# A change to a kernel

A Trainium2 kernel in raw Bass. Each change is traced through the code before it is run; then its result is given, and at the end why.

## The inputs

From the reference program:

~~~python
kernel_name = 'mk_lm_tower_d1_tok_ids1024_r4_af2e3e'
~~~

The reference program's inputs, by name, type and shape:

~~~text
x: int32 [16, 256]
L0_tok_w: float32 [50257, 256]
L0_attn_cos: float32 [512, 128]
L0_attn_sin: float32 [512, 128]
L0_attn_Wq: float32 [256, 1024]
L0_attn_Wk: float32 [256, 3072]
L0_attn_Wv: float32 [256, 3072]
L0_attn_Wb: float32 [256, 24]
L0_attn_Wa: float32 [256, 8]
L0_attn_A_log: float32 [8]
L0_attn_dt_bias: float32 [8]
L0_attn_conv_q: float32 [1024, 4]
L0_attn_conv_k: float32 [3072, 4]
L0_attn_conv_v: float32 [3072, 4]
L0_attn_Wg: float32 [256, 1024]
L0_attn_rms_weight: float32 [128]
L0_attn_Wo: float32 [1024, 256]
L0_ffn_router_w: float32 [8, 256]
L0_ffn_w1: float32 [8, 256, 1024]
L0_ffn_b1: float32 [8, 1024]
L0_ffn_w2: float32 [8, 1024, 256]
L0_ffn_b2: float32 [8, 256]
~~~

## The kernel

This version passes the check below. Parts that the changes do not touch are left out, as marked.

~~~python
from contextlib import ExitStack
import concourse.bass as bass
from concourse import mybir
ALU = mybir.AluOpType
ACT = mybir.ActivationFunctionType
F32 = mybir.dt.float32
BF16 = mybir.dt.bfloat16
I32 = mybir.dt.int32
AX_X = mybir.AxisListType.X
P = 128
B, T, D = 16, 256, 256
N = B * T
H, HD, NH, CS = 8, 128, 3, 4
KD_ = D // P
E, F = 8, 1024
CAP = -(-3 * N // (2 * E))
C = 32
NC_ = T // C
R = NH * C
CB = B * C
IT = H * NC_
LEVELS = 5
TT = 2 * NH + 1
QT = NH
GATE = TT
G_MIN = -104.0
# ... lines 27 to 36 stand in the diff
          rms_weight, wo, router_w, w1, b1, w2, b2, out):
    with ExitStack() as ctx:
        def sem(name):
            return ctx.enter_context(nc.semaphore(name))
        h_dram = nc.dram_tensor("h_dram", [N, D], F32, kind="Internal").ap()
        o_dram = nc.dram_tensor("o_dram", [H, P, B, T], F32, kind="Internal").ap()
        xe_dram = nc.dram_tensor("xe_dram", [TRASH + N, D], F32, kind="Internal").ap()
        ye_dram = nc.dram_tensor("ye_dram", [TRASH, D], F32, kind="Internal").ap()
        ident = ctx.enter_context(nc.sbuf_tensor("ident", [P, P], F32))
        with ExitStack() as attn:
            def sb(name, shape, dt=F32):
                return attn.enter_context(nc.sbuf_tensor(name, shape, dt))
            t = {}
            t["xnT"] = sb("xnT", [P, KD_, NC_, CB])
            t["glog"] = sb("glog", [C, (IT + 1) * B])
            t["beta"] = sb("beta", [R, IT * B])
            t["neg_eg"] = sb("neg_eg", [R, IT * B])
# ... lines 54 to 63 stand in the diff
            t["eps_rms"] = sb("eps_rms", [P, 1])
            embed(nc, t, ident, x, w_tok, wb, wa, a_log, dt_bias, h_dram, xe_dram, sem)
            attention(nc, t, ident, wq, wk, wv, wg, conv_q, conv_k, conv_v, o_dram, sem)
        k = {"h2": ctx.enter_context(nc.sbuf_tensor("h2", [P, NT, D], F32)),
             "weight": ctx.enter_context(nc.sbuf_tensor("weight", [P, NT], F32)),
             "slot": ctx.enter_context(nc.sbuf_tensor("slot_of", [P, NT], I32))}
        project_and_route(nc, k, ident, wo, rms_weight, router_w, h_dram, o_dram, xe_dram, sem)
        experts(nc, ident, w1, b1, w2, b2, xe_dram, ye_dram, sem)
        combine(nc, k, ye_dram, out, sem)
def embed(nc, t, ident, x, w_tok, wb, wa, a_log, dt_bias, h_dram, xe_dram, sem):
    QN = 4
    QT_ = NT // QN
    with ExitStack() as ctx:
        def sb(name, shape, dt=F32):
            return ctx.enter_context(nc.sbuf_tensor(name, shape, dt))
# ... lines 79 to 99 left out
        pg = ctx.enter_context(nc.psum_tensor("pg", [P, 2, 512], F32))
# ... lines 101 to 124 left out
        def _(sp):
# ... lines 126 to 130 left out
            sp.dma_start(dtb[:, :], dt_bias.unsqueeze(0).to_broadcast([C, H])).then_inc(s_small, 16)
            sp.dma_start(alog[:, :], a_log.unsqueeze(0).to_broadcast([C, H])).then_inc(s_small, 16)
# ... lines 133 to 143 left out
        def _(pool):
            pool.wait_ge(s_ids, 16)
            for j in range(NT):
                pool.indirect_dma_start(rows[:, j, :], None, w_tok,
                                        bass.IndirectOffsetOnAxis(ap=ids[:, j:j + 1], axis=0)
                                        ).then_inc(s_rows[j // QT_], 16)
            cnt = [0]
            def step(ins):
                cnt[0] += 1
                ins.then_inc(s_cst, 1)
                pool.wait_ge(s_cst, cnt[0])
            def sel(ap, pattern, base, cm, op):
                step(pool.affine_select(out=ap, in_=ap, compare_op=op, fill=0.0, base=base,
                                        pattern=pattern, channel_multiplier=cm))
            step(pool.memset(ident[:, :], 1.0))
            sel(ident[:, :], [[-1, P]], 0, 1, ALU.is_equal)
            step(pool.memset(t["tri"][:, :], 1.0))
            sel(t["tri"][:, :], [[1, C]], 0, -1, ALU.is_ge)
# ... lines 162 to 168 stand in the diff
                nb = C // (2 * w)
                sel(lm[:, lev, :], [[0, NH], [-2 * w, nb], [0, w]], -w, 1, ALU.is_ge)
                sel(lm[:, lev, :], [[0, NH], [2 * w, nb], [0, w]], 2 * w - 1, -1, ALU.is_ge)
            step(pool.memset(dm[:, :, 0:NH, :], -1.0))
            step(pool.memset(dm[:, :, NH, :], 1.0))
            step(pool.memset(m0[:, :, :], 0.0))
            for i in range(NH):
                sel(dm[:, i, 0:i + 1, :], [[0, i + 1], [1, C]], 0, -1, ALU.is_gt)
                sel(dm[:, i, i + 1:, :], [[0, NH - i], [1, C]], 0, -1, ALU.is_ge)
                if i < NH - 1:
                    later = m0[:, i, C * (i + 1):]
                    step(pool.memset(later, 1.0))
                    sel(later, [[0, NH - 1 - i], [1, C]], 0, -1, ALU.is_equal)
            pool.drain().then_inc(s_lm, 1)
        @block.vector
        def _(dve):
            done = [0]
            def step(ins):
                done[0] += 1
                ins.then_inc(s_v, 1)
                dve.wait_ge(s_v, done[0])
            dve.memset(zrow[:, :, :], 0.0).then_inc(s_zero, 1)
            step(dve.memset(eps_ln[:, :], LN_EPS))
# ... lines 192 to 203 stand in the diff
                dve.wait_ge(s_rows[q], 16 * QT_)
                step(dve.tensor_reduce(stat[:, 0, qs], rows[:, qs, :], AX_X, ALU.add))
                step(dve.tensor_scalar(stat[:, 0, qs], stat[:, 0, qs], -1.0 / D, None, ALU.mult))
                step(dve.tensor_tensor(xn[:, qs, :], rows[:, qs, :],
                                       stat[:, 0, qs].unsqueeze(2).to_broadcast([P, QT_, D]), ALU.add))
                dve.tensor_scalar(stat[:, 2, qs], stat[:, 0, qs], 0.0, None, ALU.mult).then_inc(s_cent, 1)
                dve.wait_ge(s_sq, q + 1)
                dve.tensor_reduce(stat[:, 1, qs], sq[:, :, :], AX_X, ALU.add).then_inc(s_var, 1)
                dve.wait_ge(s_sd, q + 1)
                step(dve.reciprocal(stat[:, 3, qs], stat[:, 2, qs]))
                dve.tensor_tensor(xn[:, qs, :], xn[:, qs, :],
                                  stat[:, 3, qs].unsqueeze(2).to_broadcast([P, QT_, D]),
                                  ALU.mult).then_inc(s_xn, 1)
            dve.wait_ge(s_gc, NC_)
# ... lines 218 to 224 left out
            step(dve.tensor_tensor(s3[0], gt3[:, :, H * NH:].rearrange("p m h -> p h m"),
                                   dtb[:, :].unsqueeze(2).to_broadcast([C, H, P]), ALU.add))
            step(dve.tensor_scalar(soft[:, 1, :], soft[:, 0, :], -1.0, None, ALU.mult))
            dve.tensor_tensor(soft[:, 1, :], soft[:, 0, :], soft[:, 1, :], ALU.min).then_inc(s_gv, 1)
            dve.wait_ge(s_ga, 2)
            step(dve.tensor_scalar(soft[:, 3, :], soft[:, 2, :], 1.0, None, ALU.add))
            dve.tensor_scalar(soft[:, 4, :], soft[:, 3, :], -1.0, None, ALU.add).then_inc(s_gv, 1)
# ... lines 232 to 235 left out
            step(dve.tensor_tensor(soft[:, 4, :], soft[:, 4, :], soft[:, 2, :], ALU.mult))
            step(dve.tensor_tensor(soft[:, 4, :], soft[:, 4, :], soft[:, 1, :], ALU.add))
            step(dve.scalar_tensor_tensor(out=soft[:, 4, :], in0=soft[:, 0, :], scalar=0.0,
                                          in1=soft[:, 4, :], op0=ALU.max, op1=ALU.add))
            step(dve.tensor_scalar(expa[:, :], expa[:, :], -1.0, None, ALU.mult))
            step(dve.tensor_tensor(s3[4], s3[4], expa[:, :].unsqueeze(2).to_broadcast([C, H, P]),
                                   ALU.mult))
            dve.tensor_scalar(t["glog"][:, 0:n_gl], soft[:, 4, :], G_MIN, None, ALU.max).then_inc(s_gv, 1)
            dve.wait_ge(s_ga, 4)
            step(dve.tensor_scalar(t["beta"][:, :], t["beta"][:, :], 0.5, 0.5, ALU.mult, ALU.add))
            step(dve.reciprocal(t["beta"][:, :], t["beta"][:, :]))
            dve.wait_ge(s_eg, 2)
            step(dve.tensor_scalar(t["neg_eg"][:, :], t["neg_eg"][:, :], -1.0, None, ALU.mult))
# ... lines 249 to 255 left out
        def _(act):
            def evac(m):
                act.wait_ge(s_tr, m + 1)
                k, j4 = m % 2, m // 2
                act.copy(xv[:, k, 0:NC_, 2 * j4:2 * j4 + 2, :].rearrange("p c b t -> p b c t"),
                         pt[:, m % 4, :].rearrange("p (b c t) -> p b c t", b=2, c=NC_)).then_inc(s_xt, 1)
            for q in range(QN):
# ... lines 263 to 266 left out
                act.activation(stat[:, 2, qs], stat[:, 1, qs], ACT.Sqrt, bias=eps_ln[:, :],
# ... lines 268 to 270 left out
            for c in range(NC_):
# ... lines 272 to 274 left out
            act.activation(expa[:, :], alog[:, :], ACT.Exp).then_inc(s_ga, 1)
            act.wait_ge(s_gv, 1)
            act.activation(soft[:, 2, :], soft[:, 1, :], ACT.Exp).then_inc(s_ga, 1)
            act.wait_ge(s_ga, 2)
            act.activation(soft[:, 1, :], soft[:, 2, :], ACT.Ln, bias=one32[:, :]).then_inc(s_ga, 1)
            act.activation(t["beta"][:, :], t["beta"][:, :], ACT.Exp, scale=-1.0).then_inc(s_ga, 1)
            for m in range(2):
                act.wait_ge(s_g, NC_ + m + 1)
                act.activation(t["neg_eg"][:, m * 512:(m + 1) * 512], pg[0:R, m, :],
                               ACT.Exp).then_inc(s_eg, 1)
        @block.tensor
        def _(pe):
# ... lines 287 to 300 left out
            for c in range(NC_):
                if c >= 2:
                    pe.wait_ge(s_gc, c - 1)
                for k in range(KD_):
                    mm = pe.matmul(pg[0:C, c % 2, :], wab[:, k, :], t["xnT"][:, k, c, :],
                                   start=(k == 0), stop=(k == KD_ - 1))
                mm.then_inc(s_g, 1)
            pe.wait_ge(s_gv, 3)
            pe.wait_ge(s_gc, NC_)
# ... lines 310 to 313 left out
def attention(nc, t, ident, wq, wk, wv, wg, conv_q, conv_k, conv_v, o_dram, sem):
    with ExitStack() as ctx:
        def sb(name, shape, dt=F32):
            return ctx.enter_context(nc.sbuf_tensor(name, shape, dt))
        w_h = sb("w_h", [P, KD_, TT + 1, P])
        cw = sb("cw", [P, TT, CS])
        raw = sb("raw", [P, TT, B, C + CS - 1])
        cv = sb("cv", [P, TT, B, C])
        kq = sb("kq", [P, B, NH + 1, C])
        vq = sb("vq", [P, B, NH, C])
# ... lines 324 to 331 stand in the diff
        zt = sb("zt", [R, B, R])
        yt = sb("yt", [R, B, R])
        p2 = sb("p2", [R, B, R // 2])
        p2l = sb("p2l", [R, B, R])
        state = sb("state", [P, B, HD])
        vs = sb("vs", [R, B, HD])
        kd = sb("kd", [R, B, HD])
        xs = sb("xs", [P, B, HD])
        gate_n = sb("gate_n", [P, CB])
        gate = sb("gate", [P, CB])
        osq = sb("osq", [P, CB])
        rt = sb("rt", [P, CB])
        og = sb("og", [P, CB])
        sm = sb("sm", [R, 6, B])
        sdec = sb("sdec", [P, B])
# ... lines 347 to 354 left out
        GW = [wa_, wb_]
        GT = [ta, tb]
        KKB = [wa_, wb_, tb[:, 0, :], tb[:, 1, :]]
        KSB = [tb[:, 0, :], tb[:, 1, :], ta[:, 0, :], ta[:, 1, :]]
        XB = [wa_, wb_, tb[:, 0, :], tb[:, 1, :]]
        SUB = [ta[:, 1, :], wa_, wb_, tb[:, 0, :]]
        o_ps, rms_ps, n_ps = ta[:, 0, :], tb[:, 1, :], ta[:, 1, :]
# ... lines 362 to 368 stand in the diff
        NCV = (CS - 1) * TT
        NTOK = 4
        def lo_hi(ap3, lev, half):
            w = 1 << lev
            return ap3.rearrange("p b (m two w) -> p b m two w", two=2, w=w)[:, :, :, half, :]
        block = ctx.enter_context(nc.Block())
        @block.sync
        def _(sp):
            def load_head(h):
                for k in range(KD_):
                    rowsl = slice(k * P, (k + 1) * P)
                    for src, t0, n in ((wk, 0, NH), (wv, NH + 1, NH)):
                        v = src[rowsl, :].rearrange("p (i h c) -> p i h c", i=NH, h=H)
                        for i in range(NH):
                            sp.dma_start(w_h[:, k, t0 + i, :], v[:, i, bass.ds(h, 1), :].rearrange(
                                "p a c -> p (a c)")).then_inc(S["w"], 16)
                    for src, t0 in ((wq, QT), (wg, GATE)):
                        v = src[rowsl, :].rearrange("p (h c) -> p h c", h=H)
                        sp.dma_start(w_h[:, k, t0, :], v[:, bass.ds(h, 1), :].rearrange(
                            "p a c -> p (a c)")).then_inc(S["w"], 16)
                for src, t0, n in ((conv_k, 0, NH), (conv_q, QT, 1), (conv_v, NH + 1, NH)):
                    v = src.rearrange("(i h p) w -> p i h w", i=n, h=H)
                    sp.dma_start(cw[:, t0:t0 + n, :], v[:, :, bass.ds(h, 1), :].rearrange(
                        "p i a w -> p i (a w)"), allow_slow_non_contiguous=True).then_inc(S["w"], 16)
            def store(h, c, it):
                sp.wait_ge(S["og"], it + 1)
                sp.dma_start(o_dram[bass.ds(h, 1), :, :, bass.ds(c * C, C)].rearrange("a p b t -> (a p) b t"),
                             og[:, :].rearrange("p (b t) -> p b t", b=B)).then_inc(S["stored"], 16)
            sp.sem_inc(S["stored"], 16)
            load_head(0)
            with sp.Fori(0, H - 1) as h:
                with sp.Fori(0, NC_ - 1) as c:
                    store(h, c, h * NC_ + c)
                load_head(h + 1)
                store(h, NC_ - 1, h * NC_ + NC_ - 1)
            with sp.Fori(0, NC_ - 1) as c:
                store(H - 1, c, (H - 1) * NC_ + c)
            load_head(0)
            store(H - 1, NC_ - 1, IT - 1)
            sp.wait_ge(S["stored"], 16 * (IT + 1))
            sp.wait_ge(S["w"], 16 * W_DMAS * (H + 1))
        @block.tensor
        def _(pe):
            def item(kind, a, base, k, it, chunk):
                bank = pj[:, k % 2, :]
                if not (it is None and k < 2):
# ... lines 415 to 423 stand in the diff
                        mm = pe.matmul(bank, w_h[:, h2, tile, :], chunk(h2),
                                       start=(h2 == 0), stop=(h2 == KD_ - 1))
                else:
                    src = kq if kind == "kn" else vq
                    for j in range(4):
                        mm = pe.transpose(bank[0:R, j * HD:(j + 1) * HD],
                                          src[:, 4 * a + j, 0:NH, :], ident[:, :])
                mm.then_inc(S["item"], 1)
            pe.wait_ge(S["w"], 16 * W_DMAS)
            for k, (kind, a) in enumerate(FIRST):
                item(kind, a, 0, k, None, lambda h2: t["xnT"][:, h2, 0, :])
            with pe.Fori(0, IT) as it:
                base = it * NS + N0
                nxt = (it + 1) % NC_
                def chunk(h2):
                    return t["xnT"][:, h2, bass.ds(nxt, 1), :].rearrange("p a c -> p (a c)")
                todo = [(k, *s) for k, s in enumerate(STREAM)]
                def stream(n):
                    for _ in range(n):
                        k, kind, a = todo.pop(0)
                        if kind == "c" and a == 0:
                            pe.wait_ge(S["w"], wneed)
                        item(kind, a, base, k, it, chunk)
                wneed = ((it + 1) // NC_ + 1) * (16 * W_DMAS)
                pe.wait_ge(S["ksq"], it + 1)
                pe.wait_ge(S["state"], it * 4 + 1)
                for b in range(B):
                    mm = pe.matmul(n_ps[0:R, b:b + 1], ksq[:, b, :, :], t["ones"][:, 0:1],
                                   start=True, stop=True)
                mm.then_inc(S["norm"], 1)
                pe.wait_ge(S["silu"], (it + 1) * TT)
                for g in range(4):
                    if g == 3:
                        pe.wait_ge(S["sn"], it + 1)
                    for j in range(4):
                        b = 4 * g + j
                        mm = pe.matmul(KKB[g][0:R, j * P:(j + 1) * P], kq[:, b, 0:NH, :],
                                       kq[:, b, :, :], start=True, stop=True)
                    mm.then_inc(S["kkp"], 1)
                stream(6)
                for g in range(2):
# ... lines 465 to 467 left out
                    for j in range(8):
                        mm = pe.transpose(GT[g][0:R, j // 4, (j % 4) * P:(j % 4) * P + R],
                                          yt[:, 8 * g + j, :], ident[0:R, 0:R])
                    mm.then_inc(S["z0t"], 1)
                stream(2)
                for lev in range(LEVELS):
                    last = lev == LEVELS - 1
                    for g in range(2):
                        if lev == 0:
                            pe.wait_ge(S["z0"], 2 * it + g + 1)
                        else:
                            pe.wait_ge(S["zadd"], 2 * LEVELS * it + 2 * lev + g - 1)
                        for j in range(8):
                            b = 8 * g + j
                            mm = pe.matmul(GW[g][0:R, j * R // 2:(j + 1) * R // 2], up[0:R, b, 0:NH, :],
                                           lo_hi(zt, lev, 0)[:, b], start=True, stop=True)
                        mm.then_inc(S["p2"], 1)
                    stream(N_AFTER[lev][0])
                    for g in range(2):
# ... lines 487 to 489 left out
                        for j in range(8):
# ... lines 491 to 495 left out
                            mm = pe.matmul(GW[g][0:R, j * R // 2:(j + 1) * R // 2], lhs, rhs,
                                           start=True, stop=True)
                        mm.then_inc(S["zn"], 1)
                    stream(N_AFTER[lev][1])
                    if not last:
                        for g in range(2):
                            pe.wait_ge(S["zadd"], 2 * LEVELS * it + 2 * lev + g + 1)
                            for j in range(8):
                                mm = pe.transpose(GT[g][0:R, j // 4, (j % 4) * P:(j % 4) * P + R],
                                                  zt[:, 8 * g + j, :], ident[0:R, 0:R])
                            mm.then_inc(S["ytt"], 1)
                assert not todo
                for g in range(4):
                    for j in range(4):
                        b = 4 * g + j
                        mm = pe.matmul(KSB[g][:, j * HD:(j + 1) * HD], kq[:, b, :, :],
                                       state[:, b, :], start=True, stop=True)
                    mm.then_inc(S["ks"], 1)
                for g in range(4):
# ... lines 515 to 521 left out
                    for j in range(4):
                        b = 4 * g + j
                        mm = pe.matmul(XB[g][0:R, j * HD:(j + 1) * HD], yt[:, b, :], vs[:, b, :],
                                       start=True, stop=True)
                    mm.then_inc(S["x"], 1)
                pe.wait_ge(S["qs"], 4 * (it + 1))
                pe.wait_ge(S["small"], NSM * (it + 1))
                for g in range(4):
                    pe.wait_ge(S["xo"], 4 * it + g + 1)
                    for j in range(4):
                        b = 4 * g + j
                        mm = pe.matmul(o_ps[:, b * C:(b + 1) * C], xs[:, b, :], up[:, b, NH, :],
                                       start=True, stop=True)
                mm.then_inc(S["o"], 1)
                for g in range(4):
                    for j in range(4):
                        b = 4 * g + j
# ... lines 539 to 547 stand in the diff
                bank = pj[:, k % 2, :]
                nxt = 0 if it is None else it + 1
                act.wait_ge(S["item"], base + k + 1)
                if kind == "d":
# ... lines 552 to 563 stand in the diff
                    act.copy(raw[:, a, :, CS - 1:], bank)
                    ins = act.mul(cv[:, a, :, :], bank, cw[:, a, CS - 1:CS])
                elif kind == "g":
                    if it is not None:
                        act.wait_ge(S["gate"], it + 1)
                    ins = act.activation(gate_n[:, :], bank, ACT.Silu)
                elif kind == "kn":
                    if a == 0:
                        act.wait_ge(S["small"], NSM * it + 4)
                    for j in range(4):
                        b = 4 * a + j
                        ins = act.mul(kd[:, b, :], bank[0:R, j * HD:(j + 1) * HD], sm[:, 3, b:b + 1])
                else:
                    for j in range(4):
                        b = 4 * a + j
                        ins = act.mul(vs[:, b, :], bank[0:R, j * HD:(j + 1) * HD], sm[:, 4, b:b + 1])
                ins.then_inc(S["item_out"], 1)
            def silu(tile, it):
                nxt = 0 if it is None else it + 1
                act.wait_ge(S["conv"], nxt * NCV + (CS - 1) * (tile + 1))
                dst = kq[:, :, tile, :] if tile <= QT else vq[:, :, tile - QT - 1, :]
                act.activation(dst, cv[:, tile, :, :], ACT.Silu).then_inc(S["silu"], 1)
            for k, (kind, a) in enumerate(FIRST):
                item(kind, a, 0, k, None)
            for tile in range(TT):
                silu(tile, None)
            with act.Fori(0, IT) as it:
                base = it * NS + N0
                todo = [(k, *s) for k, s in enumerate(STREAM)]
                def stream(n):
                    for _ in range(n):
                        k, kind, a = todo.pop(0)
                        item(kind, a, base, k, it)
                act.wait_ge(S["small"], NSM * it + 1)
                act.activation(sm[:, 4, :], sm[:, 0, :], ACT.Sqrt).then_inc(S["sn"], 1)
                act.wait_ge(S["sn"], it + 1)
                stream(6)
                for g in range(2):
# ... lines 602 to 604 left out
                    act.copy(zt[:, 8 * g:8 * g + 8, :],
                             GT[g][0:R, :, :].rearrange("p k (j r) -> p (k j) r", r=P)[:, :, 0:R]
                             ).then_inc(S["z0"], 1)
# ... lines 608 to 615 left out
                            src = GT[g][0:R, :, :].rearrange("p k (j m two w) -> p (k j) m two w",
                                                            two=2, w=w, m=P // (2 * w))
                            act.copy(lo_hi(yt, lev, 1)[:, 8 * g:8 * g + 8],
                                     src[:, :, 0:R // (2 * w), 1, :]).then_inc(S["y"], 1)
                for g in range(4):
                    act.wait_ge(S["ks"], 4 * it + g + 1)
                    act.copy(xs[R:, 4 * g:4 * g + 4, :], KSB[g][R:, :]).then_inc(S["qs"], 1)
# ... lines 623 to 629 stand in the diff
                act.activation(osq[:, :], o_ps, ACT.Square).then_inc(S["osq"], 1)
                for tile in range(NH, TT):
                    silu(tile, it)
                act.wait_ge(S["rms"], it + 1)
                act.activation(rt[:, :], rms_ps, ACT.Sqrt, bias=t["eps_rms"][:, :]).then_inc(S["rt"], 1)
        @block.vector
        def _(dve):
            def halo(keep, n):
                dve.tensor_scalar(raw[:, :, :, 0:CS - 1].rearrange("p t b w -> p (t b) w"),
                                  raw[:, :, :, C:].rearrange("p t b w -> p (t b) w"),
                                  keep, None, ALU.mult).then_inc(S["halo"], 1)
            def conv(tile, it):
                base = 0 if it is None else it * NS + N0
                k = (FIRST if it is None else STREAM).index(("c", tile))
                nxt = 0 if it is None else it + 1
                dve.wait_ge(S["item_out"], base + k + 1)
                for i in range(CS - 2, -1, -1):
                    n = nxt * NCV + (CS - 1) * tile + (CS - 2 - i)
                    if i < CS - 2:
                        dve.wait_ge(S["conv"], n)
                    dve.scalar_tensor_tensor(out=cv[:, tile, :, :], in0=raw[:, tile, :, i:i + C],
                                             scalar=cw[:, tile, i:i + 1], in1=cv[:, tile, :, :],
                                             op0=ALU.mult, op1=ALU.add).then_inc(S["conv"], 1)
            dve.memset(p2l[:, :, :], 0.0)
            dve.memset(state[:, :, :], 0.0).then_inc(S["state"], 1)
            dve.memset(raw[:, :, :, 0:CS - 1], 0.0).then_inc(S["halo"], 1)
            dve.wait_ge(S["w"], 16 * W_DMAS)
            for tile in range(TT):
                conv(tile, None)
# ... lines 659 to 664 stand in the diff
                dve.reciprocal(sm[:, 1, :], sm[:, 0, :]).then_inc(S["small"], 1)
# ... lines 666 to 675 stand in the diff
                for g in range(4):
                    dve.wait_ge(S["kkp"], 4 * it + g + 1)
                    for j in range(4):
                        b = 4 * g + j
                        ins = dve.scalar_tensor_tensor(
                            out=up[0:R, b, :, :], in0=KKB[g][0:R, j * P:(j + 1) * P].rearrange(
# ... lines 682 to 688 stand in the diff
                    dve.wait_ge(S["u0"], 2 * it + g + 1)
                    dve.tensor_reduce(tok[:, 0, bs], u0[0:C, bs, C:2 * C], AX_X, ALU.add).then_inc(S["tok"], 1)
                    dve.tensor_reduce(tok[:, 1, bs], u0[C:2 * C, bs, 2 * C:], AX_X, ALU.add
                                      ).then_inc(S["tok"], 1)
                    dve.wait_ge(S["tok"], nt + 2)
                    dve.tensor_tensor(tok[:, 0, bs], tok[:, 0, bs], tok[:, 1, bs], ALU.mult
                                      ).then_inc(S["tok"], 1)
                    dve.wait_ge(S["tok"], nt + 3)
                    dve.tensor_tensor(tok2[:, :, :], tok[:, 0, bs].unsqueeze(2).to_broadcast([C, 8, C]),
                                      ident[0:C, 0:C].unsqueeze(1).to_broadcast([C, 8, C]), ALU.mult
# ... lines 699 to 701 left out
                    dve.tensor_tensor(yt[0:C, bs, 2 * C:], yt[0:C, bs, 2 * C:], tok2[:, :, :],
                                      ALU.add).then_inc(S["y0"], 1)
                conv(0, it)
                conv(1, it)
                for lev in range(LEVELS):
                    last = lev == LEVELS - 1
                    for g in range(2):
# ... lines 709 to 711 left out
                        mask = t["lmask"][:, lev, :].unsqueeze(1).to_broadcast([R, 8, R // 2])
                        if last:
                            w = C // 2
                            dve.tensor_tensor(
                                lo_hi(p2l, lev, 0)[:, 8 * g:8 * g + 8],
                                src.rearrange("p j (m w) -> p j m w", w=w),
                                mask.rearrange("p j (m w) -> p j m w", w=w), ALU.mult).then_inc(S["p2m"], 1)
                        else:
                            dve.tensor_tensor(p2[:, 8 * g:8 * g + 8, :], src, mask,
                                              ALU.mult).then_inc(S["p2m"], 1)
                    if lev == 0:
                        conv(2, it)
                    for g in range(2):
# ... lines 725 to 729 left out
                        dve.tensor_tensor(
                            dst, GW[g][0:R, 0:4 * R].rearrange("p (j m w) -> p j m w", j=8, w=w), dst,
                            ALU.add).then_inc(S["zadd"], 1)
                    if lev < 4:
                        conv(lev + 3, it)
                for g in range(4):
# ... lines 736 to 738 left out
                    for j in range(4):
                        b = 4 * g + j
                        ins = dve.scalar_tensor_tensor(
                            out=vs[:, b, :], in0=KSB[g][0:R, j * HD:(j + 1) * HD],
                            scalar=sm[:, 5, b:b + 1], in1=vs[:, b, :], op0=ALU.mult, op1=ALU.add)
                    ins.then_inc(S["r"], 1)
                for g in range(4):
                    dve.wait_ge(S["su"], 4 * it + g + 1)
                    for j in range(4):
                        b = 4 * g + j
                        ins = dve.scalar_tensor_tensor(
                            out=state[:, b, :], in0=state[:, b, :], scalar=sdec[:, b:b + 1],
                            in1=SUB[g][:, j * HD:(j + 1) * HD], op0=ALU.mult, op1=ALU.add)
                    ins.then_inc(S["state"], 1)
                dve.wait_ge(S["rt"], it + 1)
                dve.reciprocal(rt[:, :], rt[:, :]).then_inc(S["rr"], 1)
                dve.wait_ge(S["rr"], it + 1)
                dve.tensor_tensor(rt[:, :], o_ps, rt[:, :], ALU.mult).then_inc(S["t1"], 1)
        @block.gpsimd
        def _(pool):
            def make_gtri(it):
                g = t["glog"][:, 0:B] if it is None else t["glog"][:, bass.ds((it + 1) * B, B)]
                pool.tensor_tensor(gtri[:, :, :], g.unsqueeze(2).to_broadcast([C, B, C]),
                                   t["tri"][:, :].unsqueeze(1).to_broadcast([C, B, C]),
                                   ALU.mult).then_inc(S["gtri"], 1)
            def make_dt(base, it):
                k = (FIRST if it is None else STREAM).index(("d", 0))
# ... lines 766 to 772 stand in the diff
                pool.wait_ge(S["silu"], nxt * TT + NH)
                pool.tensor_tensor(ksq[:, :, :, :], kq[:, :, 0:NH, :], kq[:, :, 0:NH, :],
                                   ALU.mult).then_inc(S["ksq"], 1)
            make_gtri(None)
            make_dt(0, None)
            make_ksq(0)
            with pool.Fori(0, IT) as it:
                base = it * NS + N0
                pool.wait_ge(S["silu"], (it + 1) * TT)
# ... lines 782 to 787 stand in the diff
                    pool.wait_ge(S["up"], 4 * it + 2 * g + 2)
                    pool.tensor_tensor(u0[:, bs, :], up[0:R, bs, 0:NH, :].rearrange("p b i c -> p b (i c)"),
                                       t["mask0"][:, :].unsqueeze(1).to_broadcast([R, 8, R]),
                                       ALU.mult).then_inc(S["u0"], 1)
                pool.wait_ge(S["stored"], 16 * (it + 1))
                pool.sem_inc(S["passed"], 1)
                pool.tensor_copy(gate[:, :], gate_n[:, :]).then_inc(S["gate"], 1)
                for g in range(2):
                    bs = slice(8 * g, 8 * g + 8)
                    pool.wait_ge(S["u0"], 2 * it + g + 1)
                    pool.tensor_tensor(yt[:, bs, :], u0[:, bs, :],
                                       ident[0:R, 0:R].unsqueeze(1).to_broadcast([R, 8, R]),
# ... lines 800 to 805 stand in the diff
    G = 4
    NG = NT // G
    GT_ = G * P
    with ExitStack() as ctx:
        def sb(name, shape, dt=F32):
            return ctx.enter_context(nc.sbuf_tensor(name, shape, dt))
# ... lines 812 to 837 left out
        pr = [ctx.enter_context(nc.psum_tensor(f"pr{u}", [P, G, D], F32)) for u in range(2)]
        tp = ctx.enter_context(nc.psum_tensor("tp", [P, KD_, 512], F32))
        lp = ctx.enter_context(nc.psum_tensor("lp", [P, 512], F32))
        cp = ctx.enter_context(nc.psum_tensor("cp", [P, 512], F32))
# ... lines 842 to 844 left out
        s_c, s_ws, s_pr, s_hs, s_keep, s_v = (sem("c_" + n) for n in ("c", "ws", "pr", "hs", "keep", "v"))
# ... lines 846 to 858 left out
        def _(sp):
            sp.dma_start(wo_s[:, :, :], wo.rearrange("(h p) n -> p h n", h=H)).then_inc(s_w, 16)
            sp.dma_start(rw[:, :], rms_weight.unsqueeze(1)).then_inc(s_w, 16)
            def load(g, u):
                for hh in range(H):
                    src = o_dram[hh].rearrange("p (g b) t -> p g (b t)", b=GT_ // T)
                    sp.dma_start(o_in[:, u, hh, :], src[:, bass.ds(g, 1), :].rearrange(
                        "p a c -> p (a c)")).then_inc(s_in[u], 16)
                sp.dma_start(h_in[:, u, :, :], h_v[bass.ds(g, 1)].rearrange(
# ... lines 868 to 878 left out
        def _(pool):
            n = [0]
            def step(ins):
                n[0] += 1
                ins.then_inc(s_c, 1)
# ... lines 884 to 893 left out
            def body(g, u, more):
                pool.wait_ge(s_hs, g + 3)
                pool.sem_inc(s_passed, 1)
                pool.tensor_copy(k["h2"][:, bass.ds(g * G, G), :], hs[:, :, :]).then_inc(s_keep, 1)
                pool.wait_ge(s_slot, g + 1)
                pool.sem_inc(s_passed, 1)
                for j in range(G):
                    pool.indirect_dma_start(xe_dram, bass.IndirectOffsetOnAxis(ap=slot[:, u, j:j + 1], axis=0),
                                            xc[:, u, j, :], None).then_inc(s_scat, 16)
                pool.wait_ge(s_scat, g * (16 * G) + 16 * G)
                pool.sem_inc(s_sent, 1)
            groups(pool, body)
        @block.tensor
        def _(pe):
            def project(g, u):
                pe.wait_ge(s_in[u], GROUP_IN * (g // 2 + 1))
                pe.wait_ge(s_hs, g + 1)
                for j in range(G):
                    for hh in range(H):
                        mm = pe.matmul(pr[u][:, j, :], o_in[:, u, hh, j * P:(j + 1) * P], wo_s[:, hh, :],
                                       start=(hh == 0), stop=(hh == H - 1))
                mm.then_inc(s_pr, 1)
# ... lines 916 to 920 left out
            def body(g, u, more):
# ... lines 922 to 924 left out
                for kk in range(KD_):
                    for j in range(G):
                        mm = pe.transpose(tp[:, kk, j * P:(j + 1) * P], xc[:, u, j, kk * P:(kk + 1) * P],
                                          ident[:, :])
                mm.then_inc(s_tr, 1)
                pe.wait_ge(s_xt, g + 1)
                for j in range(G):
                    for kk in range(KD_):
                        mm = pe.matmul(lp[:, j * E:(j + 1) * E], xT[:, kk, j * P:(j + 1) * P], rt_w[:, kk, :],
                                       start=(kk == 0), stop=(kk == KD_ - 1))
                mm.then_inc(s_lg, 1)
# ... lines 936 to 940 left out
                for i in range(G):
                    mm = pe.matmul(cp[:, G * E:(G + 1) * E], onesb[:, :], ohb[:, i, :],
                                   start=(i == 0), stop=(i == G - 1))
                mm.then_inc(s_pos, 1)
            groups(pe, body)
        @block.scalar
        def _(act):
            act.wait_ge(s_w, 32)
            for hh in range(H):
                ins = act.mul(wo_s[:, hh, :], wo_s[:, hh, :], rw[:, 0:1])
            ins.then_inc(s_ws, 1)
            act.wait_ge(s_ws, 2)
            def body(g, u, more):
# ... lines 954 to 956 left out
                act.activation(st[:, 2, :], st[:, 1, :], ACT.Sqrt, bias=eps[:, :],
# ... lines 958 to 961 left out
                act.activation(ex[:, :, :], lg[:, :, :], ACT.Exp).then_inc(s_ex, 1)
            groups(act, body)
        @block.vector
        def _(dve):
            dve.sem_inc(s_hs, 2)
            dve.sem_inc(s_keep, 1)
            dve.sem_inc(s_sent, 2)
# ... lines 969 to 976 left out
            def bc(a, n):
                return a.unsqueeze(2).to_broadcast([P, G, n])
            NV = 21
            def body(g, u, more):
                m = [0]
                def step(ins):
                    m[0] += 1
                    ins.then_inc(s_v, 1)
# ... lines 985 to 988 left out
                dve.tensor_tensor(hs[:, :, :], pr[u][:, :, :], h_in[:, u, :, :], ALU.add).then_inc(s_hs, 1)
                dve.wait_ge(s_hs, g + 3)
                step(dve.tensor_reduce(st[:, 0, :], hs[:, :, :], AX_X, ALU.add))
                step(dve.tensor_scalar(st[:, 0, :], st[:, 0, :], -1.0 / D, None, ALU.mult))
                dve.wait_ge(s_sent, g + 1)
                dve.tensor_tensor(xc[:, u, :, :], hs[:, :, :], bc(st[:, 0, :], D), ALU.add).then_inc(s_cen, 1)
                dve.wait_ge(s_sq, g + 1)
                dve.tensor_reduce(st[:, 1, :], sq[:, :, :], AX_X, ALU.add).then_inc(s_var, 1)
                dve.wait_ge(s_sd, g + 1)
                step(dve.reciprocal(st[:, 3, :], st[:, 2, :]))
                dve.tensor_tensor(xc[:, u, :, :], xc[:, u, :, :], bc(st[:, 3, :], D), ALU.mult).then_inc(s_xn, 1)
# ... lines 1000 to 1004 left out
                rk = rank[:, :].unsqueeze(1).to_broadcast([P, G, E])
                step(dve.tensor_scalar(tmp[:, :, :], lg[:, :, :], 0.0, None, ALU.is_ge))
                step(dve.tensor_tensor(tmp[:, :, :], tmp[:, :, :], rk, ALU.mult))
# ... lines 1008 to 1011 left out
                step(dve.tensor_reduce(sc[:, 2, :], ex[:, :, :], AX_X, ALU.add))
                step(dve.reciprocal(sc[:, 3, :], sc[:, 2, :]))
                step(dve.tensor_tensor(tmp[:, :, :], oh[:, :, :], ebase[:, :].unsqueeze(1).to_broadcast([P, G, E]),
                                       ALU.mult))
                step(dve.tensor_reduce(sc[:, 4, :], tmp[:, :, :], AX_X, ALU.add))
                dve.wait_ge(s_pos, g + 1)
                step(dve.tensor_tensor(tmp[:, :, :], cp[:, 0:G * E].rearrange("p (j e) -> p j e", e=E),
                                       carry[:, :].unsqueeze(1).to_broadcast([P, G, E]), ALU.add))
                step(dve.tensor_tensor(carry[:, :], cp[:, G * E:(G + 1) * E], carry[:, :], ALU.add))
                step(dve.tensor_tensor(tmp[:, :, :], tmp[:, :, :], oh[:, :, :], ALU.mult))
                step(dve.tensor_reduce(sc[:, 5, :], tmp[:, :, :], AX_X, ALU.add))
                step(dve.tensor_scalar(sc[:, 6, :], sc[:, 5, :], float(CAP), None, ALU.is_le))
                dve.tensor_tensor(k["weight"][:, bass.ds(g * G, G)], sc[:, 3, :], sc[:, 6, :], ALU.mult)
                step(dve.tensor_scalar(sc[:, 7, :], sc[:, 5, :], float(CAP), -1.0, ALU.min, ALU.add))
                dve.tensor_tensor(k["slot"][:, bass.ds(g * G, G)], sc[:, 7, :], sc[:, 4, :], ALU.add)
                tr = trash[:, bass.ds(g * G, G)]
                step(dve.tensor_tensor(sc[:, 5, :], sc[:, 7, :], sc[:, 4, :], ALU.add))
                step(dve.tensor_tensor(sc[:, 5, :], sc[:, 5, :], tr, ALU.subtract))
                step(dve.tensor_tensor(sc[:, 5, :], sc[:, 5, :], sc[:, 6, :], ALU.mult))
                dve.tensor_tensor(slot[:, u, :], sc[:, 5, :], tr, ALU.add).then_inc(s_slot, 1)
                assert m[0] == NV, m[0]
            groups(dve, body)
def experts(nc, ident, w1, b1, w2, b2, xe_dram, ye_dram, sem):
    JT = CAP // P
    FT = F // P
    HALF = CAP // 2
    with ExitStack() as ctx:
        def sb(name, shape, dt=F32):
            return ctx.enter_context(nc.sbuf_tensor(name, shape, dt))
# ... lines 1041 to 1049 left out
        tp = ctx.enter_context(nc.psum_tensor("d_tp", [P, 2, 512], F32))
        hp = ctx.enter_context(nc.psum_tensor("hp", [P, 4, 512], F32))
# ... lines 1052 to 1061 left out
        def _(sp):
            def load(e, u):
                def one_of(a):
                    return a[bass.ds(e, 1)]
                sp.dma_start(xe[:, u, :, :], xe_dram[bass.ds(e * CAP, CAP), :].rearrange(
# ... lines 1067 to 1081 left out
        def _(pe):
            pe.wait_ge(s_one, 1)
            with pe.Fori(0, E // 2) as i:
                for u in range(2):
                    e = i * 2 + u
                    pe.wait_ge(s_in[u], i * NL + NL)
                    for q in range(NTR):
                        pe.wait_ge(s_xt, e * NTR + (q + 1))
                        for j4 in range(4):
                            kk, j = divmod(4 * q + j4, JT)
                            mm = pe.transpose(tp[:, q % 2, j4 * P:(j4 + 1) * P],
                                              xe[:, u, j, kk * P:(kk + 1) * P], ident[:, :])
                        mm.then_inc(s_tr, 1)
                    pe.wait_ge(s_xt, e * NTR + (NTR + 2))
                    for f in range(FT):
                        for half in range(2):
                            q = 2 * f + half
                            pe.wait_ge(s_g, e * NH2 + (q + 1))
                            for kk in range(KD_):
                                mm = pe.matmul(hp[:, q % 4, 0:HALF], w1s[:, u, kk, f * P:(f + 1) * P],
                                               xT[:, kk, half * HALF:(half + 1) * HALF],
                                               start=(kk == 0), stop=(kk == KD_ - 1))
                            mm.then_inc(s_h, 1)
# ... lines 1105 to 1113 left out
        def _(act):
            act.sem_inc(s_g, 4)
            with act.Fori(0, E // 2) as i:
                for u in range(2):
                    e = i * 2 + u
                    for q in range(NH2):
                        f, half = divmod(q, 2)
                        act.wait_ge(s_h, e * NH2 + (q + 1))
                        act.activation(hT[:, f, half * HALF:(half + 1) * HALF], hp[:, q % 4, 0:HALF],
                                       ACT.Gelu, bias=b1s[:, u, f:f + 1]).then_inc(s_g, 1)
                    act.wait_ge(s_ye, e * JT + (JT + 2))
                    act.dma_start(ye_dram[bass.ds(e * CAP, CAP), :].rearrange("(j p) d -> p j d", p=P),
# ... lines 1126 to 1129 left out
        def _(dve):
            dve.memset(one[:, :], 1.0).then_inc(s_one, 1)
            dve.sem_inc(s_xt, 2)
            dve.sem_inc(s_ye, 2)
            for u in range(2):
                dve.sem_inc(s_out[u], 16)
# ... lines 1136 to 1146 left out
def combine(nc, k, ye_dram, out, sem):
    Q = 4
    QN = NT // Q
    with ExitStack() as ctx:
# ... lines 1151 to 1156 left out
        def _(pool):
            for j in range(NT):
                pool.indirect_dma_start(yr[:, j, :], None, ye_dram,
                                        bass.IndirectOffsetOnAxis(ap=k["slot"][:, j:j + 1], axis=0)
                                        ).then_inc(s_y[j // QN], 16)
        @block.vector
        def _(dve):
            for q in range(Q):
                qs = slice(q * QN, (q + 1) * QN)
                dve.wait_ge(s_y[q], 16 * QN)
                dve.tensor_tensor(yr[:, qs, :], yr[:, qs, :],
                                  k["weight"][:, qs].unsqueeze(2).to_broadcast([P, QN, D]),
                                  ALU.mult).then_inc(s_m, 1)
                dve.wait_ge(s_m, q + 1)
                dve.tensor_tensor(yr[:, qs, :], yr[:, qs, :], k["h2"][:, qs, :], ALU.add).then_inc(s_a, 1)
# ... lines 1172 to 1182 left out
def kernel(**inputs):
# ... lines 1184 to 1188 left out
    for name in _INS:
        a = np.ascontiguousarray(inputs[name])
        arrays[f"in_{name}"] = a
        args.append(nc.dram_tensor(f"in_{name}", a.shape, mybir.dt.from_np(a.dtype), kind="ExternalInput").ap())
    out = nc.dram_tensor("out_h", (B, T, D), F32, kind="ExternalOutput").ap()
# ... lines 1194 to 1196 left out
~~~

## The check

Each version is built for the chip and then run in the instruction-level simulator with its race detector on. The run must end, and the outputs must be finite and agree with the reference within bounds. A version can fail by a data race, a semaphore race, a deadlock, NaN or inf, wrong values, a read of memory that it has not written, or a refusal by the build. The simulator fills memory that was never written with NaN and refuses most reads of bytes that still belong to an earlier tile.

## Change 1, to the kernel above

~~~diff
--- before.py
+++ after.py
@@ -27,10 +27,9 @@
 LN_EPS, L2_EPS, RMS_EPS = 1e-5, 1e-6, 1e-5
 NT = N // P
 TRASH = E * CAP
-STREAM = [("kn", 0), ("d", 0), ("kn", 1), ("e", 0), ("c", 0), ("kn", 2), ("c", 1), ("kn", 3),
-          ("c", 2), ("vn", 0), ("c", 3), ("vn", 1), ("c", 4), ("vn", 2), ("c", 5), ("vn", 3),
-          ("c", 6), ("g", 0)]
-FIRST = [s for s in STREAM if s[0] in "decg"]
+STREAM = [("c", 0), ("c", 1), ("d", 0), ("s", 0), ("kn", 0), ("c", 2), ("kn", 1), ("c", 3), ("kn", 2),
+          ("kn", 3), ("c", 4), ("vn", 0), ("c", 5), ("vn", 1), ("c", 6), ("vn", 2), ("vn", 3), ("g", 0)]
+FIRST = [s for s in STREAM if s[0] in "dscg"]
 N0, NS = len(FIRST), len(STREAM)
 N_AFTER = [(1, 1), (1, 1), (1, 1), (1, 1), (1, 0)]
 def build(nc, x, w_tok, wq, wk, wv, wb, wa, a_log, dt_bias, conv_q, conv_k, conv_v, wg,
@@ -54,10 +53,9 @@
             t["keep"] = sb("keep", [P, IT + 1])
             t["start"] = sb("start", [P, IT + 1])
             t["tri"] = sb("tri", [C, C])
-            t["suf3"] = sb("suf3", [C, R])
+            t["suf3"] = sb("suf3", [C, P])
             t["ones"] = sb("ones", [P, P])
             t["one_d"] = sb("one_d", [P, P])
-            t["eps_d"] = sb("eps_d", [P, P])
             t["dmask"] = sb("dmask", [R, NH + 1, C])
             t["mask0"] = sb("mask0", [R, R])
             t["lmask"] = sb("lmask", [R, LEVELS, R // 2])
@@ -162,7 +160,7 @@
             step(pool.memset(tri3[:, :], 1.0))
             sel(tri3[:, :], [[0, NH], [1, C]], 0, -1, ALU.is_ge)
             step(pool.memset(t["suf3"][:, :], 1.0))
-            sel(t["suf3"][:, :], [[0, NH], [-1, C]], 0, 1, ALU.is_gt)
+            sel(t["suf3"][:, 0:R], [[0, NH], [-1, C]], 0, 1, ALU.is_gt)
             step(pool.memset(lm[:, :, :], 1.0))
             for lev in range(LEVELS):
                 w = 1 << lev
@@ -192,12 +190,11 @@
             step(dve.memset(one32[:, :], 1.0))
             dve.memset(t["ones"][:, :], 1.0)
             dve.memset(t["one_d"][:, :], 1.0 / HD)
-            dve.memset(t["eps_d"][:, :], RMS_EPS * HD)
             dve.memset(t["eps_rms"][:, :], RMS_EPS * HD * L2_EPS)
             step(dve.memset(t["keep"][:, :], 1.0))
             step(dve.memset(t["start"][:, :], 0.0))
             dve.memset(t["keep"][:, ::NC_], 0.0)
-            dve.memset(t["start"][:, ::NC_], -1e30)
+            dve.memset(t["start"][R:, ::NC_], -1e30)
             dve.memset(t["glog"][:, IT * B:], 0.0)
             for q in range(QN):
                 qs = slice(q * QT_, (q + 1) * QT_)
@@ -324,8 +321,8 @@
         ksq = sb("ksq", [P, B, NH, C])
         qsq = sb("qsq", [P, CB])
         gtri = sb("gtri", [C, B, C])
-        ed = sb("ed", [R, B, C])
-        egb = sb("egb", [P, B, C])
+        ed = sb("ed", [P, B, C])
+        sdn = sb("sdn", [P, B])
         dt_ = sb("dt_", [R, B, NH + 1, C])
         up = sb("up", [P, B, NH + 1, C])
         u0 = sb("u0", [R, B, R])
@@ -362,7 +359,7 @@
         S = {n: sem("m_" + n) for n in (
             "w", "item", "item_out", "norm", "kkp", "z0t", "qs", "tok", "p2", "zn", "ytt", "ks", "x",
             "o", "su", "rms", "small", "up", "y0", "p2m", "zadd", "r", "state", "halo", "conv", "rr",
-            "t1", "sn", "z0", "y", "xo", "silu", "osq", "rt", "gtri", "dt", "ksq", "qsq",
+            "t1", "sn", "z0", "y", "xo", "silu", "osq", "oqs", "rt", "gtri", "dt", "ksq", "qsq",
             "gate", "u0", "yi", "og", "stored", "passed")}
         W_DMAS = 2 * 8 + 3
         NSM = 7
@@ -415,9 +412,9 @@
                     pe.wait_ge(S["item_out"], base + k - 1)
                 if kind == "d":
                     pe.wait_ge(S["gtri"], 1 if it is None else it + 2)
-                    mm = pe.matmul(bank[0:R, :], t["suf3"][:, :], gtri[:, :, :], start=True, stop=True)
-                elif kind == "e":
-                    mm = pe.matmul(bank, t["ones"][0:C, :], gtri[:, :, :], start=True, stop=True)
+                    mm = pe.matmul(bank, t["suf3"][:, :], gtri[:, :, :], start=True, stop=True)
+                elif kind == "s":
+                    mm = pe.matmul(bank[:, 0:B], t["ones"][0:C, :], gtri[:, :, C - 1], start=True, stop=True)
                 elif kind in "cg":
                     tile = a if kind == "c" else GATE
                     for h2 in range(KD_):
@@ -539,9 +536,8 @@
                         mm = pe.matmul(SUB[g][:, j * HD:(j + 1) * HD], kd[:, b, :], xs[0:R, b, :],
                                        start=True, stop=True)
                     mm.then_inc(S["su"], 1)
-                pe.wait_ge(S["osq"], it + 1)
-                pe.matmul(rms_ps, t["one_d"][:, :], osq[:, :], start=True, stop=False)
-                pe.matmul(rms_ps, t["eps_d"][:, :], qsq[:, :], start=False, stop=True).then_inc(S["rms"], 1)
+                pe.wait_ge(S["oqs"], it + 1)
+                pe.matmul(rms_ps, t["one_d"][:, :], osq[:, :], start=True, stop=True).then_inc(S["rms"], 1)
         @block.scalar
         def _(act):
             def item(kind, a, base, k, it):
@@ -552,12 +548,10 @@
                     if it is not None:
                         act.wait_ge(S["dt"], it + 1)
                         act.wait_ge(S["small"], NSM * (it + 1))
-                    ins = act.activation(ed[:, :, :], bank[0:R, :], ACT.Exp)
-                elif kind == "e":
-                    if it is not None:
-                        act.wait_ge(S["small"], NSM * (it + 1))
                     bias = t["start"][:, 0:1] if it is None else t["start"][:, bass.ds(nxt, 1)]
-                    ins = act.activation(egb[:, :, :], bank, ACT.Exp, bias=bias)
+                    ins = act.activation(ed[:, :, :], bank, ACT.Exp, bias=bias)
+                elif kind == "s":
+                    ins = act.activation(sdn[:, :], bank[:, 0:B], ACT.Exp)
                 elif kind == "c":
                     if a == 0:
                         act.wait_ge(S["halo"], 1 if it is None else it + 2)
@@ -623,7 +617,7 @@
                 for g in range(4):
                     act.wait_ge(S["x"], 4 * it + g + 1)
                     act.copy(xs[0:R, 4 * g:4 * g + 4, :], XB[g][0:R, :]).then_inc(S["xo"], 1)
-                act.wait_ge(S["qsq"], it + 1)
+                act.wait_ge(S["qsq"], 2 * it + 1)
                 for tile in range(NH):
                     silu(tile, it)
                 act.wait_ge(S["o"], it + 1)
@@ -659,6 +653,8 @@
             with dve.Fori(0, IT) as it:
                 base = it * NSM
                 cols = bass.ds(it * B, B)
+                dve.wait_ge(S["conv"], NCV * (it + 1))
+                halo(t["keep"][:, bass.ds(it + 1, 1)], it)
                 dve.wait_ge(S["norm"], it + 1)
                 dve.tensor_scalar(sm[:, 0, :], n_ps[0:R, 0:B], L2_EPS, None, ALU.add).then_inc(S["small"], 1)
                 dve.wait_ge(S["small"], base + 1)
@@ -666,10 +662,11 @@
                 dve.wait_ge(S["small"], base + 2)
                 dve.tensor_tensor(sm[:, 2, :], sm[:, 1, :], t["beta"][:, cols], ALU.mult).then_inc(S["small"], 1)
                 dve.wait_ge(S["small"], base + 3)
-                dve.tensor_tensor(sm[:, 3, :], sm[:, 2, :], ed[:, :, C - 1], ALU.mult).then_inc(S["small"], 1)
+                dve.tensor_tensor(sm[:, 3, :], sm[:, 2, :], ed[0:R, :, C - 1], ALU.mult).then_inc(S["small"], 1)
                 dve.tensor_copy(sm[:, 5, :], t["neg_eg"][:, cols]).then_inc(S["small"], 1)
-                dve.tensor_copy(sdec[:, :], egb[:, :, C - 1]).then_inc(S["small"], 1)
-                dve.tensor_tensor(up[R:, :, NH, :], egb[R:, :, :],
+                dve.tensor_scalar(sdec[:, :], sdn[:, :], t["keep"][:, bass.ds(it, 1)], None, ALU.mult
+                                  ).then_inc(S["small"], 1)
+                dve.tensor_tensor(up[R:, :, NH, :], ed[R:, :, :],
                                   ident[R:, R:].unsqueeze(1).to_broadcast([C, B, C]),
                                   ALU.mult).then_inc(S["small"], 1)
                 dve.wait_ge(S["dt"], it + 1)
@@ -682,7 +679,6 @@
                                 "p (i c) -> p i c", c=C),
                             scalar=sm[:, 2, b:b + 1], in1=dt_[:, b, :, :], op0=ALU.mult, op1=ALU.mult)
                     ins.then_inc(S["up"], 1)
-                halo(t["keep"][:, bass.ds(it + 1, 1)], it)
                 for g in range(2):
                     bs = slice(8 * g, 8 * g + 8)
                     nt = NTOK * (2 * it + g)
@@ -766,7 +762,7 @@
                 pool.wait_ge(S["item_out"], base + k + 1)
                 if it is not None:
                     pool.wait_ge(S["up"], 4 * (it + 1))
-                pool.tensor_tensor(dt_[:, :, :, :], ed[:, :, :].unsqueeze(2).to_broadcast([R, B, NH + 1, C]),
+                pool.tensor_tensor(dt_[:, :, :, :], ed[0:R, :, :].unsqueeze(2).to_broadcast([R, B, NH + 1, C]),
                                    t["dmask"][:, :, :].unsqueeze(1).to_broadcast([R, B, NH + 1, C]),
                                    ALU.mult).then_inc(S["dt"], 1)
             def make_ksq(nxt):
@@ -782,6 +778,10 @@
                 pool.wait_ge(S["norm"], it + 1)
                 pool.tensor_tensor(qsq[:, :].rearrange("p (b c) -> p b c", c=C), kq[:, :, QT, :], kq[:, :, QT, :],
                                    ALU.mult).then_inc(S["qsq"], 1)
+                pool.wait_ge(S["qsq"], 2 * it + 1)
+                pool.sem_inc(S["passed"], 1)
+                pool.tensor_scalar(qsq[:, :], qsq[:, :], RMS_EPS * HD * HD, None, ALU.mult
+                                   ).then_inc(S["qsq"], 1)
                 make_gtri(it)
                 for g in range(2):
                     bs = slice(8 * g, 8 * g + 8)
@@ -800,6 +800,8 @@
                                        ALU.add).then_inc(S["yi"], 1)
                 make_dt(base, it)
                 make_ksq(it + 1)
+                pool.wait_ge(S["osq"], it + 1)
+                pool.tensor_tensor(osq[:, :], osq[:, :], qsq[:, :], ALU.add).then_inc(S["oqs"], 1)
                 pool.wait_ge(S["t1"], it + 1)
                 pool.tensor_tensor(og[:, :], rt[:, :], gate[:, :], ALU.mult).then_inc(S["og"], 1)
 def project_and_route(nc, k, ident, wo, rms_weight, router_w, h_dram, o_dram, xe_dram, sem):
~~~

### Trace

1. The hunks, in order.
- `STREAM` is reordered, still 18 items: `e` is gone, `s` is new, `c0` comes first. `FIRST` filters on `"dscg"`, 10 items as before.
- `suf3` grows to [C, P] and `eps_d` goes. The select covers `suf3[:, 0:R]` only. `start` gets -1e30 on rows 96 to 127 only.
- `ed` becomes [P, B, C], `egb` goes, `sdn` [P, B] is new, and so is semaphore `oqs`.
- PE: `d` fills 128 rows and `s` writes `bank[:, 0:B]`. The rms group becomes one matmul, behind `oqs`.
- ACT: `d` takes the bias, `s` writes `sdn`, and the `qsq` wait is `2 * it + 1`.
- DVE: `halo` moves to the loop head behind a `conv` wait. `sdec`, `sm[:, 3]` and `up[R:]` get new sources.
- Pool: `qsq` is scaled in place, and `osq` gets `qsq` added in place with `oqs`.

2. Does the wider `d` give what `egb` gave? `suf3` columns 96 to 127 keep the memset 1.0, so rows 96 to 127 of the product sum all 32 rows of `gtri`, which is the old ones-matmul. Columns 0 to 95 keep the strict mask, with bias 0.0 there. `up[R:, ...]` takes `ed[R:]` and `ident[R:, R:]`, both starting at partition 96. The 512 fp32 of output fill one bank. Values agree.

3. `s`: the moving operand `gtri[:, :, C - 1]` is [32, 16]. `tri` has its last column all ones, so the result is the full sum per batch. Old `sdec` was zero at head starts through the -1e30 bias at index `nxt`; new `sdec` multiplies by `keep[it]`, zero at 0, 8, 16 and so on. The exponent is computed for `it` during `it - 1`, so the indices match.

4. Who writes `ed` and `sdn` before the first read? DVE ran `conv(6, None)`, which waits for `item_out` 9 (`c6` is index 8 in `FIRST`); `d` and `s` are indices 2 and 3 on in-order ACT. In the loop `conv(6)` waits for `base + 15`, past `base + 4`. The overwrite at trip `it` follows ACT's `act.wait_ge(S["small"], NSM * (it + 1))` in `d`, and `s` follows on the same strict FIFO. The seven `small` increments (`sm` 0, 1, 2, 3, 5, `sdec`, `up`) include every DVE read of both buffers. Pool's read of `ed` is covered by `S["dt"], it + 1`.

5. Could `make_gtri(it)` overwrite `gtri` under PE's `s`? Pool passed `S["norm"], it + 1`, and PE issues that norm after the previous trip's `d` and `s`; matmuls complete in program order.

6. Moved `halo`. It copies columns 32 to 34 to 0 to 2. `dve.wait_ge(S["conv"], NCV * (it + 1))` asks 21 at trip 0 and 42 at trip 1, the count after all seven tiles of three taps. ACT's `c0` waits for `halo` `it + 2`: 2 at trip 0, given by the initial memset and this halo. DVE issues it before waiting for `norm`, so it blocks nothing.

7. Does `c0` first create a cycle through the weights? At `it` = 7 PE asks two full loads. SP issues load 2 after `og` 7, the end of trip 6, needing nothing of trip 7. At 63 it asks 9; SP issues 1 + 7 + 1 = 9. `w_h` is overwritten only after `og`, which follows all that trip's stream matmuls. The `c` matmuls, including a = 0, still precede `g`.

8. Item counts. Printed PE calls take 6 + 2 + 9 = 17, one short of 18, in both versions. List length and `N_AFTER` are the same, so the remaining call lies in lines left out and the assert cannot change its result.

9. Conv waits: `c0` to `c6` move from k = 4, 6, 8, 10, 12, 14, 16 to 0, 1, 5, 7, 10, 12, 14. Every one is earlier, so no DVE wait becomes harder.

10. What did the late `c6` supply? Formerly `conv(6)` waited for `base + 17`, and PE's item 17 waited for `base + 16`, both covering `vn3` at k = 15. Now `vn3` is k = 16: `conv(6)` covers up to 14, and item 17's bank wait covers k = 0 to 15. Is DVE's `vs` update for g = 3 ordered after ACT's write? Its waits are in lines 736 to 738, left out: three lines ahead of the inner loop. An explicit `item_out` wait that covers `vn3`, or one on `qs`, would close it. The printed lines do not decide this. `kd` is safe: `kn3` is k = 9, below 16.

11. Rms arithmetic. Old: sum(osq)/HD + `RMS_EPS * HD` times sum(qsq). New: (osq + `RMS_EPS * HD * HD` qsq)/HD, summed. Equal.

12. Pool's chain. The scaling waits for `qsq` `2 * it + 1`: 1, 3, and 127 at the last trip, met only by the square. ACT uses the same value to protect `kq` tile `QT`, whose only Pool read is that square. The later add has no `qsq` wait of its own. The Trainium skill's GPSIMD page warns that consecutive Pool instructions are not a barrier between cores. Here every operand keeps its partitions, and `pool.wait_ge(S["u0"], 2 * it + g + 1)` waits on later Pool instructions; each core finishes its share of the scaling before them. That orders it.

13. `osq`: Pool waits `S["osq"]`, adds, increments `oqs`; PE reads behind `oqs`. ACT's next write of `osq` follows its `rms` wait. The next square overwrites `qsq` after Pool's `t1` wait, which descends from `oqs`. No cycle: Pool's `make_ksq` needs silu 0 to 2, issued by ACT before `osq`, and ACT waits for `rms` only afterwards.

14. `start` is zeroed with a stepped memset before the rows from 96 are overwritten, so that order holds. Embed lines that might read rows 0 to 95 of `start` are left out. SBUF shrinks (`egb` 2048 and `eps_d` 512 bytes go; 128 and 64 come). Pool's new operands are all SBUF.

15. No printed fault was found. The riskiest new access is Pool's `osq` plus scaled `qsq`, closed by the `osq` and `u0` waits; the remaining doubt is `vn3` against `vs`, a possible data race depending on unseen waits. The forecast is a pass.

Verdict before the run: it passes the check (chance of passing: 75 in 100).

### Result

The version passed the check.

## Why change 1 passed

A near version failed with a data race:

~~~text
RaceCondition: Single-core race (core 0)
WRITE(raw) without proper synchronization with prior op READ(raw) which is DVE instruction #93, but this WRITE is only synchronized with DVE instructions through #92.
[cut]
~~~

From that version to this one:

~~~diff
--- before.py
+++ after.py
@@ -654,4 +654,5 @@
                 base = it * NSM
                 cols = bass.ds(it * B, B)
+                dve.wait_ge(S["conv"], NCV * (it + 1))
                 halo(t["keep"][:, bass.ds(it + 1, 1)], it)
                 dve.wait_ge(S["norm"], it + 1)
@@ -779,4 +780,5 @@
                                    ALU.mult).then_inc(S["qsq"], 1)
                 pool.wait_ge(S["qsq"], 2 * it + 1)
+                pool.sem_inc(S["passed"], 1)
                 pool.tensor_scalar(qsq[:, :], qsq[:, :], RMS_EPS * HD * HD, None, ALU.mult
                                    ).then_inc(S["qsq"], 1)
~~~

The easiest place to break was the moved `halo`. It writes columns 0 to 2 of `raw`, and the last tap of each `conv` (`i = 0`) reads them. Inside `conv` a wait on `S["conv"]` stands only before later taps: the last tap of tile 6 waits for 20, and nothing there waits for that tap itself.

The near version lacked `dve.wait_ge(S["conv"], NCV * (it + 1))`. Its message reports a `WRITE(raw)` synchronized only through #92, while #93 reads `raw`. Likely the pair is trip 0's `halo` and the prologue's last tap, because tap three's own wait covers only the taps before it. The rule follows from the message and the repair together: program order between two compute instructions on DVE does not count as synchronization. The added wait asks 21 at trip 0, which includes that tap.

On later trips the previous `dve.wait_ge(S["rt"], it + 1)` already covers it, since ACT runs `silu(6)`, behind `conv`, before `rt`.

In the kernel before the change `halo` stood after the `kkp` waits. PE issues those products behind `pe.wait_ge(S["silu"], (it + 1) * TT)`, and `silu` waits for `conv`.

The other added line, `pool.sem_inc(S["passed"], 1)`, is tied to no message shown; its effect alone is not run.

On a chip. No chip run of this version is shown, and a pass in the simulator leaves that open.

The trace in hindsight. The forecast was right. Step 6 decided it: it quotes the `conv` wait and counts 21 and 42 correctly, though it does not name the last tap's read of `raw` as the access that the wait protects. Step 15 ranks the `osq` plus `qsq` add as riskiest, while the near run failed at `halo`.

Step 10 left `vn3` against `vs` open because the waits are left out; the pass settles that the simulator finds no race there, not which line prevents it. Step 8 rested on left-out lines for the eighteenth stream call, and the build passing settles that `assert not todo` holds. Step 14's doubt about `start` rows 0 to 95 is settled for the simulator by the agreeing outputs.

To carry over. When a write is moved earlier on its own engine, list the waits it used to follow and check that one still covers the last earlier read of those bytes, on the first trip after the prologue too.
